# Multi-query causal attention with null key, output projection, layer norm and residual

A Trainium2 kernel in Tile, and a series of changes to it. Each change is traced through the code, then its result is given.

The kernel normalizes 64 batches of 128 tokens, projects queries in groups of four batches and keys and values per batch, and runs `step(n)` for n from -6 to 62 with several batches in flight. TensorE forms scores and value sums in PSUM, ScalarE takes exponentials, VectorE reduces and transposes 32×32 blocks, and GpSimd adds bias and scales. For most batches `blocks_T` transposes the weights in `S[b]` into the single `sb` slot, and `blocks_move` sends those blocks by DMA to the key-major buffer `aTb`, which `values` multiplies with the value rows. Batches 62 and 63 fill that buffer through `attn_T_pe`, and from batch 56 on a second buffer serves the odd batches. Tracked dependencies between accesses, and slot releases that wait for all accessors of a tile, order the engines and the DMAs.

## The inputs

The reference program's inputs, by name, type and shape:

~~~text
x: float32 [64, 128, 512]
fside_16xSxS_0: float32 [16, 128, 128]
cond_64: float32 [64, 64]
mask_BxS_bk0: bool [64, 128]
L0_cond_g_in: float32 [512]
L0_cond_null_attn_bias: float32 [16]
L0_cond_Wq: float32 [512, 1024]
L0_cond_Wkv: float32 [512, 128]
L0_cond_Wo: float32 [1024, 512]
L0_cond_g_out: float32 [512]
~~~

## The kernel

This version passes the check below.

~~~python
from contextlib import ExitStack
import concourse.bass as bass
import concourse.tile as tile
from concourse import mybir
from concourse.masks import make_identity
from concourse._compat import with_exitstack
FP = mybir.dt.float32
U8 = mybir.dt.uint8
AF = mybir.ActivationFunctionType
ALU = mybir.AluOpType
AX = mybir.AxisListType
PSUM = bass.MemoryType.PSUM
@with_exitstack
def kernel_body(
    ctx: ExitStack,
    tc: tile.TileContext,
    x: bass.AP,
    attn_bias: bass.AP,
    cond: bass.AP,
    mask: bass.AP,
    g_in: bass.AP,
    null_bias: bass.AP,
    w_q: bass.AP,
    w_kv: bass.AP,
    w_o: bass.AP,
    g_out: bass.AP,
    out: bass.AP,
):
    nc = tc.nc
    B, N, DIM = x.shape
    H = attn_bias.shape[0]
    DH = w_kv.shape[1] // 2
    P = 128
    KC = DIM // P
    NC = H // 2
    HC = NC // 2
    GB = 4
    NG = B // GB
    TOK = GB * N
    KVN = 2 * DH + H
    Q = 32
    NQ = P // Q
    NF = NC // 2
    R8 = 2 * NF
    NL = DH
    ROW = 1 + NL + N + 1
    LK, UK = slice(1, 1 + NL), slice(1 + NL, 1 + NL + N)
    assert NQ == GB and NQ == KC
    EPS = 1e-5
    NEG = -1.0e38
    XB = 3
    assert N == P and DH == 64 and TOK == 512
    ctx.enter_context(tc.manual_schedule())
    const = ctx.enter_context(tc.tile_pool(name="const", bufs=1))
    ps_s = ctx.enter_context(tc.tile_pool(name="ps_s", bufs=1, space=PSUM))
    ps_q = ctx.enter_context(tc.tile_pool(name="ps_q", bufs=1, space=PSUM))
    ps_y = ctx.enter_context(tc.tile_pool(name="ps_y", bufs=1, space=PSUM))
    ps_w = ctx.enter_context(tc.tile_pool(name="ps_w", bufs=2, space=PSUM))
    xp = ctx.enter_context(tc.tile_pool(name="xp", bufs=XB))
    rp = ctx.enter_context(tc.tile_pool(name="rp", bufs=2))
    xs, res, m8s = {}, {}, {}
    def load_x(m):
        g, t = divmod(m, GB)
        xs[m] = xp.tile([P, DIM], FP, tag="x", name=f"x_{m}")
        if g < 2:
            nc.sync.dma_start(out=xs[m], in_=x[m])
        else:
            nc.sync.dma_start(
                out=xs[m], in_=x[g * GB : (g + 1) * GB, t * Q : (t + 1) * Q, :]
            )
    def load_res(b):
        res[b] = rp.tile([P, DIM], FP, tag="res", name=f"res_{b}")
        nc.sync.dma_start(out=res[b], in_=x[b])
    gp = ctx.enter_context(tc.tile_pool(name="gp", bufs=2))
    def loads_late(n):
        if 1 <= n and not plain(n - 1):
            load_res(n - 1)
        if 0 <= n and plain(n):
            load_res(n)
        for m in (n + 13, n + 14):
            if m < B and (m > 2 * GB + 2) == (m == n + 14):
                load_x(m)
    def load_mask(g):
        m8s[g] = gp.tile([P, TOK], U8, tag="m8", name=f"m8_{g}")
        nc.sync.dma_start(
            out=m8s[g],
            in_=mask[g * GB : (g + 1) * GB].rearrange("b n -> (b n)").partition_broadcast(P),
        )
    wq = const.tile([P, KC, H * DH], FP, name="wq")
    gin = const.tile([P, KC], FP, name="gin")
    gin8 = const.tile([P, KC], FP, name="gin8")
    wkv = const.tile([P, KC, KVN], FP, name="wkv")
    nkb = const.tile([P, DH], FP, name="nkb")
    nvb = const.tile([P, DH], FP, name="nvb")
    nv2 = const.tile([P, 1], FP, name="nv2")
    nbh = const.tile([P, H], FP, name="nbh")
    biasp = const.tile([P, R8, NL + N], FP, name="biasp")
    wo = const.tile([P, NC, DIM], FP, name="wo")
    gob = const.tile([P, DIM], FP, name="gob")
    wq_r = w_q.rearrange("(kc p) f -> p kc f", p=P)
    for m in range(XB):
        load_x(m)
    xs[XB] = rp.tile([P, DIM], FP, tag="res", name=f"x_{XB}")
    nc.sync.dma_start(out=xs[XB], in_=x[XB])
    nc.scalar.dma_start(out=gin, in_=g_in.rearrange("(kc p) -> p kc", p=P))
    for kc in (2, 0):
        nc.scalar.dma_start(out=wq[:, kc, :], in_=wq_r[:, kc, :])
    for kc in (3, 1):
        nc.sync.dma_start(out=wq[:, kc, :], in_=wq_r[:, kc, :])
    nc.sync.dma_start(out=nkb, in_=cond[0].partition_broadcast(P))
    nc.sync.dma_start(
        out=wkv[:, :, 0 : 2 * DH], in_=w_kv.rearrange("(kc p) f -> p kc f", p=P)
    )
    def load_second():
        nc.sync.dma_start(out=nbh, in_=null_bias.partition_broadcast(P))
        nc.sync.dma_start(out=nvb, in_=cond[1].partition_broadcast(P))
        load_mask(0)
        for m in (4, 5, 6):
            load_x(m)
        load_bias(1)
        for r in range(2):
            nc.sync.dma_start(
                out=nv2[r * DH : (r + 1) * DH, :], in_=cond[1].unsqueeze(1)
            )
    def load_bias(u):
        rows = slice(u * DH, (u + 1) * DH)
        bias_r = attn_bias.rearrange("(u f r) i j -> u r i f j", u=2, r=2)[u]
        for r in range(2):
            rf = slice(r * NF, (r + 1) * NF)
            nc.sync.dma_start(out=biasp[rows, rf, 0:NL], in_=bias_r[r, 0:DH, :, 0:NL])
            nc.sync.dma_start(out=biasp[rows, rf, NL:], in_=bias_r[r, DH:N])
    def causal(u):
        rows = slice(0, P if u else DH)
        for keys, base in ((slice(0, NL), -DH * u), (slice(NL, NL + N), DH - DH * u)):
            nc.gpsimd.affine_select(
                biasp[rows, :, keys],
                biasp[rows, :, keys],
                pattern=[[0, R8], [-1, keys.stop - keys.start]],
                compare_op=ALU.is_ge,
                fill=NEG,
                base=base,
                channel_multiplier=1,
            )
    def load_late():
        nc.sync.dma_start(out=wo, in_=w_o.rearrange("(c p) e -> p c e", p=P))
        nc.sync.dma_start(out=gob, in_=g_out.partition_broadcast(P))
    ident = const.tile([P, P], FP, name="ident")
    make_identity(nc, ident)
    nhalf = const.tile([P, 1], FP, name="nhalf")
    nc.gpsimd.memset(nhalf, -0.5)
    nc.gpsimd.memset(biasp[0:DH], 0.0)
    warm = const.tile([P, 1], FP, name="warm")
    nc.scalar.activation(warm, nhalf, AF.Exp)
    aTb = const.tile([P, 6, R8, Q], FP, name="aTb")
    vnb = const.tile([P, DH + H], FP, name="vnb")
    sp = ctx.enter_context(tc.tile_pool(name="sp", bufs=2))
    bp = ctx.enter_context(tc.tile_pool(name="bp", bufs=2))
    hp = ctx.enter_context(tc.tile_pool(name="hp", bufs=2))
    small = ctx.enter_context(tc.tile_pool(name="small", bufs=4))
    dp = ctx.enter_context(tc.tile_pool(name="dp", bufs=2, space=bass.MemoryType.DRAM))
    xT, qT, kT, vs, nv, mneg = {}, {}, {}, {}, {}, {}
    stats = {}
    def norm_stats(m):
        st = small.tile([P, 6], FP, tag="st", name=f"st_{m}")
        nc.vector.bn_stats(st, xs[m])
        mv = small.tile([P, 2], FP, tag="mv", name=f"mv_{m}")
        nc.vector.bn_aggr(mv, st)
        rstd = small.tile([P, 1], FP, tag="rstd", name=f"rstd_{m}")
        nc.vector.tensor_scalar(rstd, mv[:, 1:2], EPS, None, ALU.add)
        nc.gpsimd.tensor_tensor(rstd, rstd, nhalf, ALU.pow)
        stats[m] = mv, rstd
    def norm_apply(m):
        mv, rstd = stats.pop(m)
        xm = xs[m]
        if m < GB:
            nc.vector.tensor_scalar(
                xm, xm, mv[:, 0:1], rstd, ALU.subtract, ALU.mult
            )
        else:
            nmr = small.tile([P, 1], FP, tag="nmr", name=f"nmr_{m}")
            nc.vector.tensor_scalar(nmr, mv[:, 0:1], rstd, -1.0, ALU.mult, ALU.mult)
            nc.scalar.activation(xm, xm, AF.Identity, bias=nmr, scale=rstd)
    def norm_T(m):
        g, t = divmod(m, GB)
        if t == 0:
            xT[g] = gp.tile([P, GB, KC, N], FP, tag="xT", name=f"xT_{g}")
        xh = xs.pop(m)
        pt = ps_w.tile([P, KC, P], FP, tag="w", name=f"pxT_{m}")
        for kc in range(KC):
            nc.tensor.transpose(pt[:, kc, :], xh[:, kc * P : (kc + 1) * P], ident)
        nc.scalar.copy(xT[g][:, t], pt)
    xbs = {}
    def tokens_T(m):
        g, t = divmod(m, GB)
        if t == 0:
            xbs[g] = hp.tile([P, NQ, KC, NQ, Q], FP, tag="xb", name=f"xb_{g}", bufs=1)
        nc.vector.transpose(
            xbs[g][:, :, :, t, :].rearrange("p j c q -> p c j q"),
            xs.pop(m).rearrange("p (c j k) -> p c j k", c=KC, k=Q),
        )
    xds = {}
    def tokens_out(g):
        xds[g] = dp.tile([P, NQ, KC * NQ * Q], FP, tag="xd", name=f"xd_{g}")
        nc.sync.dma_start(
            out=xds[g], in_=xbs.pop(g).rearrange("p j c t q -> p j (c t q)")
        )
    def tokens_in(g):
        xT[g] = gp.tile([P, GB, KC, N], FP, tag="xT", name=f"xT_{g}")
        xd = xds.pop(g).rearrange("(i p) j e -> j p i e", p=Q)
        for j in range(NQ):
            nc.sync.dma_start(
                out=xT[g][j * Q : (j + 1) * Q].rearrange("p i c n -> p i (c n)"),
                in_=xd[j],
            )
    ktok = {}
    def kv_mm(m, pkv=None):
        g, t = divmod(m, GB)
        if pkv is None:
            pkv = ps_w.tile([P, KVN], FP, tag="w", name=f"pkv_{m}")
        for kc in range(KC):
            nc.tensor.matmul(
                pkv,
                xT[g][:, t, kc, :],
                wkv[:, kc, :],
                start=(kc == 0),
                stop=(kc == KC - 1),
            )
        return pkv
    def kv_out(m, pkv):
        g, t = divmod(m, GB)
        k = bp.tile([P, 2, DH], FP, tag="ktok", name=f"ktok_{m}")
        nc.vector.tensor_copy(k, pkv[:, 0:DH].unsqueeze(1).broadcast_to([P, 2, DH]))
        ktok[m] = k
        if t == 0:
            vs[g] = hp.tile([P, GB, DH + H], FP, tag="vs", name=f"vs_{g}", bufs=3)
        nc.vector.tensor_tensor(vs[g][:, t, :], pkv[:, DH:], vnb, ALU.add)
    def nulls_move(g, ts):
        if ts.start == 0:
            nv[g] = hp.tile([P, GB, DH + H], FP, tag="nv", name=f"nv_{g}")
        lo, hi = slice(0, DH), slice(DH, P)
        n1, n0 = slice(DH, DH + R8), slice(DH + R8, DH + H)
        nc.scalar.copy(nv[g][lo, ts, n1], vs[g][lo, ts, n0])
        nc.scalar.copy(nv[g][hi, ts, n0], vs[g][hi, ts, n1])
        nc.sync.dma_start(
            out=nv[g][hi, ts, 0 : DH + R8], in_=vs[g][lo, ts, 0 : DH + R8]
        )
        nc.sync.dma_start(out=nv[g][lo, ts, n0], in_=vs[g][hi, ts, n0])
    def k_T(m, pk=None):
        if pk is None:
            pk = ps_w.tile([P, N], FP, tag="w", name=f"pkT_{m}")
        nc.tensor.transpose(pk, ktok.pop(m).rearrange("p r d -> p (r d)"), ident)
        return pk
    def kT_out(m, pk):
        kT[m] = hp.tile([P, N], FP, tag="kT", name=f"kT_{m}", bufs=6)
        nc.vector.tensor_copy(kT[m], pk)
    HK, HT, HF = KC // 2, TOK // 2, H * DH // 2
    lo_k, hi_k = slice(0, HK), slice(HK, KC)
    lo_t, hi_t = slice(0, HT), slice(HT, TOK)
    wS = const.tile([P, 3, HK, HF], FP, name="wS")
    a11, a12 = wq[:, lo_k, 0:HF], wq[:, hi_k, 0:HF]
    a21, a22 = wq[:, lo_k, HF:], wq[:, hi_k, HF:]
    s1, s2, s4 = (wS[:, i] for i in range(3))
    s3 = a21
    xS, prod, kept = {}, {}, {}
    def q_tile(g):
        qT[g] = gp.tile([P, NF, GB, 2, 2, DH], FP, tag="qT", name=f"qT_{g}")
    def q_part(g, c, lo=0, hi=GB):
        return qT[g][:, c % NF, lo:hi, :, c // NF, :]
    def q_plain(g, c):
        if c == 0:
            q_tile(g)
        pq = ps_q.tile([P, TOK], FP, tag="ac"[c % 2], name=f"pq_{g}_{c}")
        for kc in (2, 0, 3, 1):
            nc.tensor.matmul(
                pq,
                wq[:, kc, c * P : (c + 1) * P],
                xT[g][:, :, kc, :],
                start=(kc == 2),
                stop=(kc == 1),
            )
        nc.scalar.copy(
            q_part(g, c), pq.rearrange("p (t h i) -> p t h i", t=GB, h=2)
        )
    def weight_sums():
        nc.vector.tensor_tensor(s1, a21, a22, ALU.add)
        nc.vector.tensor_tensor(s2, s1, a11, ALU.subtract)
        nc.vector.tensor_tensor(s4, a12, s2, ALU.subtract)
    def weight_sum_3():
        nc.gpsimd.tensor_tensor(s3, a11, a21, ALU.subtract)
    def token_sum(g, k):
        xS[g, k] = gp.tile([P, GB // 2, HK, N], FP, tag=f"xS{k}", name=f"xS{k}_{g}", bufs=1)
        lo, hi = xT[g][:, 0 : GB // 2], xT[g][:, GB // 2 :]
        b11, b12 = lo[:, :, lo_k], hi[:, :, lo_k]
        b21, b22 = lo[:, :, hi_k], hi[:, :, hi_k]
        p, m = {
            1: (b12, b11),
            2: (b22, xS.get((g, 1))),
            3: (b22, b12),
            4: (b21, xS.get((g, 2))),
        }[k]
        nc.gpsimd.tensor_tensor(xS[g, k], p, m, ALU.subtract)
    def product(g, f, k, pool, tag, start=True):
        if start:
            prod[tag] = pool.tile([P, HT], FP, tag=tag, name=f"p{tag}_{g}_{f}_{k}")
        lo, hi = xT[g][:, 0 : GB // 2], xT[g][:, GB // 2 :]
        t1, t2, t3, t4 = (xS.get((g, i)) for i in range(1, 5))
        w, t = {
            1: (a11, lo[:, :, lo_k]),
            2: (a12, lo[:, :, hi_k]),
            3: (s4, hi[:, :, hi_k]),
            4: (a22, t4),
            5: (s1, t1),
            6: (s2, t2),
            7: (s3, t3),
        }[k]
        for kc in range(HK):
            nc.tensor.matmul(
                prod[tag],
                w[:, kc, f * P : (f + 1) * P],
                t[:, :, kc, :],
                start=(start and kc == 0),
                stop=(kc == HK - 1),
                skip_group_check=not start,
            )
    def keep(tag, name):
        kept[name] = bp.tile([P, HT], FP, tag=f"k{name}", name=f"k{name}", bufs=1)
        nc.scalar.copy(kept[name], prod[tag])
    def q_out(g, c, toks, tag, name=None):
        lo = toks.start // N
        o = q_part(g, c, lo, lo + 2)
        p = prod[tag].rearrange("p (t h i) -> p t h i", t=2, h=2)
        if name is None:
            nc.scalar.copy(o, p)
        else:
            k = kept.pop(name).rearrange("p (t h i) -> p t h i", t=2, h=2)
            nc.vector.tensor_tensor(o, p, k, ALU.add)
    S, nmax, rsum = {}, {}, {}
    def mask_neg(g):
        mneg[g] = gp.tile([P, GB, NL + N], FP, tag="mneg", name=f"mneg_{g}", bufs=1)
        m8 = m8s.pop(g).rearrange("p (t j) -> p t j", t=GB)
        for keys, m in ((slice(0, NL), m8[:, :, 0:NL]), (slice(NL, NL + N), m8)):
            nc.vector.tensor_scalar(
                mneg[g][:, :, keys], m, 0.0, NEG, ALU.is_equal, ALU.mult
            )
    def bias_add(b):
        g, t = divmod(b, GB)
        S[b] = sp.tile([P, R8, ROW], FP, tag="s", name=f"s_{b}")
        nc.gpsimd.tensor_tensor(
            S[b][:, :, 1 : ROW - 1],
            biasp,
            mneg[g][:, t].unsqueeze(1).broadcast_to([P, R8, NL + N]),
            ALU.add,
        )
    def null_copy(b):
        g, t = divmod(b, GB)
        nc.gpsimd.tensor_copy(
            S[b][:, :, 0 : ROW : ROW - 1],
            nv[g][:, t, DH:].rearrange("p (k e) -> p e k", k=2),
        )
    KEYS = LK, UK
    WITH_NULL = slice(0, 1 + NL), slice(1 + NL, ROW)
    def scores(b, hf):
        g, t = divmod(b, GB)
        nk = N if hf == 1 else NL
        ps = ps_s.tile([P, 2, NF, N], FP, tag="s", name=f"ps_{b}_{hf}")
        pv = ps.rearrange("p r f j -> p r (f j)")[:, :, 0 : NF * nk].rearrange(
            "p r (f j) -> p r f j", f=NF
        )
        for f in range(NF):
            for r in range(2):
                rows = slice(r * DH, (r + 1) * DH)
                for u in range(2):
                    nc.tensor.matmul(
                        pv[u * DH : (u + 1) * DH, r, f, :],
                        qT[g][rows, f, t, hf, u],
                        kT[b][rows, 0:nk],
                        start=True,
                        stop=True,
                    )
        pss[b, hf] = pv
    pss = {}
    def scores_add(b, hf):
        sv = S[b][:, :, KEYS[hf]].rearrange("p (r f) j -> p r f j", r=2)
        nc.vector.tensor_tensor(sv, pss.pop((b, hf)), sv, ALU.add)
    def scores_max(b, hf):
        if hf == 0:
            nmax[b] = small.tile([P, 2, R8], FP, tag="nmax", name=f"nmax_{b}")
        nc.vector.tensor_reduce(
            nmax[b][:, hf], S[b][:, :, WITH_NULL[hf]], AX.X, ALU.max, negate=True
        )
    def exps(b, hf, lo=0, hi=R8):
        if hf == 0 and lo == 0:
            rsum[b] = small.tile([P, 2, R8], FP, tag="rsum", name=f"rsum_{b}")
        for k in range(lo, hi):
            row = S[b][:, k, WITH_NULL[hf]]
            nc.scalar.activation(
                row,
                row,
                AF.Exp,
                bias=nmax[b][:, hf, k : k + 1],
                accum_out=rsum[b][:, hf, k : k + 1],
            )
    def exps_half(b, hf):
        exps(b, hf)
        rinv(b, hf)
        scale(b, hf)
    rinvs = {}
    def rinv(b, hf):
        rinvs[b, hf] = small.tile([P, R8], FP, tag="rinv", name=f"rinv_{b}_{hf}")
        nc.vector.reciprocal(rinvs[b, hf], rsum[b][:, hf])
    def scale(b, hf):
        sv = S[b][:, :, KEYS[hf]]
        nc.gpsimd.tensor_tensor(
            sv,
            sv,
            rinvs.pop((b, hf)).unsqueeze(2).broadcast_to([P, R8, sv.shape[2]]),
            ALU.mult,
        )
    oT, ys = {}, {}
    sbs = {}
    B2 = B - 8
    aTbs = [aTb]
    def second_aTb():
        aTb2 = hp.tile([P, 6, R8, Q], FP, tag="xb", name="aTb2", bufs=1)
        nc.gpsimd.memset(aTb2, 0.0)
        aTbs.append(aTb2)
    def aT_of(b):
        return aTbs[b % 2 if b >= B2 else 0]
    def blocks_T(b):
        sb = hp.tile([P, 6, R8, Q], FP, tag="sb", name=f"sb_{b}", bufs=1)
        nc.vector.transpose(
            sb.rearrange("p j e q -> p e j q"),
            S[b][:, :, 1 : ROW - 1].rearrange("p e (j k) -> p e j k", k=Q),
        )
        sbs[b] = sb
    def blocks_move(b, take=None):
        sb = sbs[b] if take == 0 else sbs.pop(b)
        count = 0
        for u in range(2):
            for i in range(2):
                src = slice((2 * u + i) * Q, (2 * u + i + 1) * Q)
                for j in range(3 + i):
                    count += 1
                    if take is not None and count % 2 != take:
                        continue
                    dst = slice(j * Q, (j + 1) * Q)
                    jL = j - 2 * u
                    jU, iU = 2 + j, 2 + 2 * u + i
                    if 0 <= jL <= i:
                        js, is_ = slice(jL, jU + 1, jU - jL), slice(i, iU + 1, iU - i)
                    else:
                        js, is_ = slice(jU, jU + 1), slice(iU, iU + 1)
                    queue = nc.scalar if take == 1 else nc.sync
                    queue.dma_start(
                        out=aT_of(b)[dst, is_].rearrange("p s e q -> p s (e q)"),
                        in_=sb[src, js].rearrange("p s e q -> p s (e q)"),
                    )
    def attn_T_pe(b):
        for r in range(2):
            rf = slice(r * NF, (r + 1) * NF)
            pt = ps_q.tile([P, NF, N], FP, tag="ac"[r], name=f"paT_{b}_{r}")
            for f in range(NF):
                nc.tensor.transpose(pt[:, f, :], S[b][:, r * NF + f, UK], ident)
            to = aT_of(b)[:, 2:, rf, :].rearrange("p s f q -> p f s q")
            pt = pt.rearrange("p f (s q) -> p f s q", q=Q)
            if r == 0:
                nc.vector.tensor_copy(to, pt)
            else:
                nc.scalar.copy(to, pt)
        pt = ps_q.tile([P, R8, DH], FP, tag="a", name=f"paL_{b}")
        for k in range(R8):
            for u in range(2):
                rows = slice(u * DH, (u + 1) * DH)
                nc.tensor.matmul(
                    pt[rows, k, :],
                    S[b][rows, k, LK],
                    ident[rows, rows],
                    start=True,
                    stop=True,
                )
        nc.vector.tensor_copy(
            aT_of(b)[:, 0:2].rearrange("p s e q -> p e s q"),
            pt.rearrange("p e (s q) -> p e s q", q=Q),
        )
    pos = {}
    def value_mm(b, u, half, keys, vals, slots, start=True):
        for r in range(2):
            nc.tensor.matmul(
                pos[b][u][r * DH : (r + 1) * DH, half],
                vals[keys, b % GB, 0:DH],
                aT_of(b)[keys, slots, r * NF : (r + 1) * NF],
                start=start,
                stop=True,
                skip_group_check=not start,
            )
    lo, hi = slice(0, DH), slice(DH, P)
    def values(b, split):
        g = b // GB
        oT[b] = bp.tile([P, NC, N], FP, tag="oT", name=f"oT_{b}")
        pos[b] = [
            ps_w.tile([P, 2, 2, NF, Q], FP, tag="w", name=f"po_{b}_{u}")
            for u in range(2)
        ]
        value_mm(b, 0, 0, lo, vs[g], slice(0, 2))
        value_mm(b, 1, 0, hi, nv[g], slice(0, 2))
        if split:
            value_mm(b, 0, 1, lo, vs[g], slice(2, 4))
            value_mm(b, 1, 1, hi, vs[g], slice(4, 6))
            done = small.tile([P, 1], FP, tag="done", name=f"done_{b}")
            nc.vector.tensor_copy(done, pos[b][1][:, 1, 0, 0, 0:1])
        else:
            value_mm(b, 0, 1, slice(0, P), vs[g], slice(2, 4))
            value_mm(b, 1, 1, slice(0, P), vs[g], slice(4, 6))
    def values_end(b, split):
        g = b // GB
        if split:
            value_mm(b, 1, 1, lo, vs[g], slice(4, 6), start=False)
            value_mm(b, 0, 1, hi, vs[g], slice(2, 4), start=False)
        po = pos.pop(b)
        for u in range(2):
            nc.scalar.activation(
                oT[b][:, u * NF : (u + 1) * NF, :].rearrange(
                    "p f (s q) -> p s f q", q=Q
                ),
                po[u].rearrange("p h i f q -> p (h i) f q"),
                AF.Identity,
                bias=nv2,
            )
    def out_mm(b):
        py = ps_w.tile([P, DIM], FP, tag="w", name=f"py_{b}")
        for c in range(NC):
            nc.tensor.matmul(
                py, oT[b][:, c, :], wo[:, c, :], start=(c == 0), stop=(c == NC - 1)
            )
        ys[b] = py
    HE = DIM // 2
    P_LAST = B - 7
    lo_e, hi_e = slice(0, HE), slice(HE, DIM)
    lo_c, hi_c = slice(0, HC), slice(HC, NC)
    wT = const.tile([P, 4, HC, HE], FP, name="wT")
    e11, e12 = wo[:, lo_c, lo_e], wo[:, lo_c, hi_e]
    e21, e22 = wo[:, hi_c, lo_e], wo[:, hi_c, hi_e]
    yS = {}
    def paired(p):
        return 1 <= p <= P_LAST and p % 2 == 1
    def plain(b):
        return not (paired(b) or paired(b - 1))
    def out_weight_sum(k):
        p, m = ((e12, e11), (e22, wT[:, 0]), (e22, e12), (e21, wT[:, 1]))[k]
        nc.gpsimd.tensor_tensor(wT[:, k], p, m, ALU.subtract)
    def out_sums(p):
        yS[p] = bp.tile([P, HC, N], FP, tag="yS", name=f"yS_{p}", bufs=1)
        h11, h12 = oT[p][:, lo_c], oT[p][:, hi_c]
        h21, h22 = oT[p + 1][:, lo_c], oT[p + 1][:, hi_c]
        nc.gpsimd.tensor_tensor(yS[p], h21, h22, ALU.add)
        nc.gpsimd.tensor_tensor(h21, h11, h21, ALU.subtract)
        nc.gpsimd.tensor_tensor(h11, yS[p], h11, ALU.subtract)
        nc.gpsimd.tensor_tensor(h12, h12, h11, ALU.subtract)
    def out_product(p, k, pool, tag, start=True):
        key = "y" + tag
        if start:
            prod[key] = pool.tile([P, HE], FP, tag=tag, name=f"py{tag}_{p}_{k}")
        a, b = oT[p], oT[p + 1] if p + 1 in oT else None
        h, w = {
            1: lambda: (a[:, lo_c], e11),
            2: lambda: (a[:, hi_c], e21),
            3: lambda: (a[:, hi_c], e22),
            4: lambda: (b[:, hi_c], wT[:, 3]),
            5: lambda: (yS[p], wT[:, 0]),
            6: lambda: (a[:, lo_c], wT[:, 1]),
            7: lambda: (b[:, lo_c], wT[:, 2]),
        }[k]()
        for c in range(HC):
            nc.tensor.matmul(
                prod[key],
                h[:, c, :],
                w[:, c, :],
                start=(start and c == 0),
                stop=(c == HC - 1),
                skip_group_check=not start,
            )
    def out_keep(tag, name, slot):
        kept[name] = bp.tile([P, HE], FP, tag=f"k{slot}", name=f"k{name}", bufs=1)
        if name == "yu2":
            nc.vector.tensor_copy(kept[name], prod["y" + tag])
        else:
            nc.scalar.copy(kept[name], prod["y" + tag])
    def out_part(b, e, tag, name=None):
        if b not in ys:
            ys[b] = hp.tile([P, DIM], FP, tag="y", name=f"y_{b}", bufs=3)
        o = ys[b][:, lo_e if e == 0 else hi_e]
        if name is None:
            nc.scalar.copy(o, prod["y" + tag])
        else:
            nc.vector.tensor_tensor(o, prod["y" + tag], kept.pop(name), ALU.add)
    yn = {}
    def pair_stats(b):
        st = small.tile([P, 6], FP, tag="st", name=f"sto_{b}")
        nc.vector.bn_stats(st, ys[b])
        mv = small.tile([P, 2], FP, tag="mvo", name=f"mvo_{b}")
        nc.vector.bn_aggr(mv, st)
        rstd = small.tile([P, 1], FP, tag="rstdo", name=f"rstdo_{b}")
        nc.vector.tensor_scalar(rstd, mv[:, 1:2], EPS, None, ALU.add)
        yn[b] = mv, rstd
    def pair_pow(b):
        nc.gpsimd.tensor_tensor(yn[b][1], yn[b][1], nhalf, ALU.pow)
    def pair_norm(b):
        mv, rstd = yn.pop(b)
        nmr = small.tile([P, 1], FP, tag="nmro", name=f"nmro_{b}")
        nc.vector.tensor_scalar(nmr, mv[:, 0:1], rstd, -1.0, ALU.mult, ALU.mult)
        yn[b] = ps_y.tile([P, DIM], FP, tag="Y", name=f"yn_{b}")
        nc.scalar.activation(yn[b], ys[b], AF.Identity, bias=nmr, scale=rstd)
    def pair_residual(b):
        z = yn.pop(b)
        nc.vector.tensor_tensor(z, z, gob, ALU.mult)
        nc.vector.tensor_tensor(ys[b], z, res.pop(b), ALU.add)
    def out_stats(b):
        st = small.tile([P, 6], FP, tag="st", name=f"sto_{b}")
        nc.vector.bn_stats(st, ys[b])
        mv = small.tile([P, 2], FP, tag="mvo", name=f"mvo_{b}")
        nc.vector.bn_aggr(mv, st)
        rstd = small.tile([P, 1], FP, tag="rstdo", name=f"rstdo_{b}")
        nc.vector.tensor_scalar(rstd, mv[:, 1:2], EPS, None, ALU.add)
        nc.gpsimd.tensor_tensor(rstd, rstd, nhalf, ALU.pow)
        y = hp.tile([P, DIM], FP, tag="y", name=f"y_{b}", bufs=3)
        nc.vector.scalar_tensor_tensor(
            y, ys.pop(b), mv[:, 0:1], gob, ALU.subtract, ALU.mult
        )
        if b == B - 1:
            nc.vector.scalar_tensor_tensor(y, y, rstd, res.pop(b), ALU.mult, ALU.add)
        else:
            yr[b] = y, rstd
        ys[b] = y
    yr = {}
    def residual(b):
        y, rstd = yr.pop(b)
        nc.scalar.activation(y, y, AF.Copy, scale=rstd)
        nc.gpsimd.tensor_tensor(y, y, res.pop(b), ALU.add)
    def store(b):
        nc.sync.dma_start(out=out[b], in_=ys.pop(b))
    def weights_q(kc):
        if kc < 2:
            nc.vector.tensor_scalar(
                wq[:, kc, :], wq[:, kc, :], gin8[:, kc : kc + 1], None, ALU.mult
            )
        else:
            nc.scalar.activation(
                wq[:, kc, :], wq[:, kc, :], AF.Copy, scale=gin8[:, kc : kc + 1]
            )
    prods = {}
    def null_order(out, heads):
        for u in range(2):
            nc.vector.tensor_copy(
                out[:, (1 - u) * R8 : (2 - u) * R8].rearrange("p (r f) -> p r f", r=2),
                heads[:, u * R8 : (u + 1) * R8].rearrange("p (f r) -> p r f", r=2),
            )
    def weights_kv_prod(kc):
        prods[kc] = sp.tile([P, H, DH], FP, tag="s", name=f"prod_{kc}")
        nc.gpsimd.tensor_tensor(
            prods[kc],
            wq[:, kc, :].rearrange("p (h d) -> p h d", d=DH),
            nkb.unsqueeze(1).broadcast_to([P, H, DH]),
            ALU.mult,
        )
    def weights_kv(kc):
        nc.vector.tensor_scalar(
            wkv[:, kc, 0 : 2 * DH], wkv[:, kc, 0 : 2 * DH], gin[:, kc : kc + 1], None, ALU.mult
        )
        nq = small.tile([P, H], FP, tag="nq", name=f"nq_{kc}")
        nc.vector.tensor_reduce(nq, prods.pop(kc), AX.X, ALU.add)
        null_order(wkv[:, kc, 2 * DH :], nq)
    def step(n):
        def ok(b, end=B):
            return 0 <= b < end
        qg, part = divmod(n + 6, GB)
        mkv, mk, mb = n + 6, n + 5, n + 11
        mns = [m for m in (n + 10, n + 12) if ok(m) and (m >= 2 * GB) == (m == n + 12)]
        q, f = ok(qg, NG), part
        last_g, last_f = divmod(n + 5, GB)
        fast, last = q and qg > 0, 0 < last_g < NG
        p12, p4, p5673 = n - 1, n - 3, n - 2
        first, third, second = paired(p12), paired(p4), paired(p5673)
        one = ok(n - 1) and plain(n - 1)
        fill = n <= 0
        soft = ok(n + 1) and not fill
        if part == 0 and ok(qg + 1, NG) and n + 6 >= 0:
            load_mask(qg + 1)
        if second:
            out_sums(p5673)
        elif ok(n + 2) and n >= 0:
            bias_add(n + 2)
            null_copy(n + 2)
        if third:
            pair_pow(p4)
        for m in mns:
            norm_stats(m)
        if fast and f == 0 and fill:
            for k in range(1, 5):
                token_sum(qg, k)
            if n == -2:
                weight_sum_3()
        if n == -4:
            bias_add(0)
            bias_add(1)
        if ok(n + 2) and n < 0:
            null_copy(n + 2)
        if third:
            out_product(p4, 4, ps_y, "X", start=False)
        if one:
            out_mm(n - 1)
            out_stats(n - 1)
        if fast:
            if f == 0:
                q_tile(qg)
            if n % 2:
                product(qg, f, 2, ps_w, "w")
        if last:
            product(last_g, last_f, 4, ps_q, "a", start=False)
        if soft:
            exps(n + 1, 0, 0, 4)
        if third:
            out_part(p4 + 1, 0, "X")
        if last:
            q_out(last_g, HC + last_f, lo_t, "a")
            product(last_g, last_f, 3, ps_q, "c", start=False)
            q_out(last_g, last_f, hi_t, "c", "u2")
        if third:
            pair_stats(p4 + 1)
        if 2 * GB <= mb < B:
            tokens_T(mb)
            if (mb + 1) % GB == 0:
                tokens_out(mb // GB)
        if (n + 7) % GB == 0 and 2 <= (n + 7) // GB < NG:
            tokens_in((n + 7) // GB)
        if soft:
            exps(n + 1, 0, 4)
            rinv(n + 1, 0)
            scale(n + 1, 0)
        if third:
            pair_pow(p4 + 1)
        if fast and f == 0 and not fill:
            for k in range(1, 3):
                token_sum(qg, k)
        if second and ok(n + 2):
            bias_add(n + 2)
            null_copy(n + 2)
        if ok(n + 1) and fill:
            exps_half(n + 1, 0)
        if part == 3 and ok(n + 3):
            nulls_move((n + 3) // GB, slice(0, GB - 1))
        if part == 0 and ok(n + 2):
            nulls_move((n + 2) // GB, slice(GB - 1, GB))
        if first:
            out_product(p12, 1, ps_y, "X")
        if fast and n % 2 == 0:
            product(qg, f, 2, ps_w, "w")
        elif q and not fast:
            q_plain(qg, 2 * f)
        if soft:
            exps(n + 1, 1, 0, 2)
        if third:
            pair_norm(p4)
            pair_residual(p4)
        if second:
            out_product(p5673, 5, ps_y, "Y")
            out_keep("Y", "yp5", "u3")
        if first:
            out_keep("X", "yp1", "p1")
            out_product(p12, 2, ps_w, "w")
            out_part(p12, 0, "w", "yp1")
        if soft:
            exps(n + 1, 1, 2, 4)
        if soft and not second:
            exps(n + 1, 1, 4, 6)
        if fast:
            product(qg, f, 1, ps_q, "a")
            keep("a", "p1")
            if n == 0:
                blocks_move(0, take=1)
            q_out(qg, f, lo_t, "w", "p1")
        if soft and not second:
            exps(n + 1, 1, 6)
            rinv(n + 1, 1)
            scale(n + 1, 1)
        if third:
            pair_norm(p4 + 1)
        if second:
            out_product(p5673, 6, ps_y, "X", start=False)
            out_keep("X", "yu2", "yu2")
        if soft and second:
            exps(n + 1, 1, 4)
            rinv(n + 1, 1)
            scale(n + 1, 1)
        for m in mns:
            norm_apply(m)
        if fast and f == 0 and not fill:
            for k in range(3, 5):
                token_sum(qg, k)
        if fast:
            product(qg, f, 5, ps_q, "c")
        if second:
            out_product(p5673, 7, ps_y, "X", start=False)
            out_part(p5673 + 1, 1, "X", "yp5")
            out_product(p5673, 3, ps_y, "Y", start=False)
            if part == 3 and q:
                mask_neg(qg)
            out_part(p5673, 1, "Y", "yu2")
        if ok(n + 1) and fill:
            exps(n + 1, 1)
        if one:
            residual(n - 1)
        if ok(n + 2):
            scores(n + 2, 0)
            scores_add(n + 2, 0)
            if ok(n + 1) and fill:
                rinv(n + 1, 1)
                scale(n + 1, 1)
        if n == B - 2:
            attn_T_pe(n)
        split = ok(n + 2)
        if ok(n):
            values(n, split)
        if third:
            pair_residual(p4 + 1)
        if soft and n + 1 < B - 2:
            blocks_T(n + 1)
        if ok(n + 2):
            scores_max(n + 2, 0)
        if n == 0:
            blocks_T(1)
        if not ok(n) and fast:
            product(qg, f, 6, ps_q, "a", start=False)
            keep("a", "u2")
        if ok(n + 2):
            scores(n + 2, 1)
            scores_add(n + 2, 1)
            scores_max(n + 2, 1)
        if ok(n):
            values_end(n, split)
        if n + 1 in sbs:
            blocks_move(n + 1)
        if fast and ok(n):
            product(qg, f, 6, ps_q, "a", start=False)
            keep("a", "u2")
        elif q and not fast:
            q_plain(qg, 2 * f + 1)
        if n + 10 < 2 * GB:
            norm_T(n + 10)
        if ok(mkv) and mkv >= GB - 1:
            pk = ps_w.tile([P, KVN + N], FP, tag="w", name=f"pk_{mkv}")
            k_T(mk, pk[:, KVN:])
            kv_mm(mkv, pk[:, 0:KVN])
        if one:
            store(n - 1)
        if third:
            store(p4)
            store(p4 + 1)
        loads_late(n)
        if fast:
            product(qg, f, 7, ps_q, "a", start=False)
            keep("a", "u3")
            q_out(qg, HC + f, hi_t, "c", "u3")
        if second:
            pair_stats(p5673)
        if ok(mkv) and mkv >= GB - 1:
            kT_out(mk, pk[:, KVN:])
            kv_out(mkv, pk[:, 0:KVN])
        if ok(mk) and not ok(mkv):
            kT_out(mk, k_T(mk))
        if n == -1:
            blocks_T(0)
            blocks_move(0, take=0)
        if 0 <= n < 4:
            out_weight_sum(n)
        if n == B2 - 2:
            second_aTb()
        if n == -4:
            for m in range(GB - 1):
                kv_out(m, kv_mm(m))
                if m:
                    kT_out(m - 1, k_T(m - 1))
        if part == 3 and 0 < qg < NG and not second:
            mask_neg(qg)
    def keep_busy(k):
        pb = ps_s.tile([P, P], FP, tag="s", name="busy")
        for _ in range(k):
            nc.tensor.matmul(pb, ident, ident, start=True, stop=True)
    nc.vector.tensor_scalar(gin8, gin, DH**-0.5, None, ALU.mult)
    norm_stats(0)
    norm_stats(1)
    norm_apply(0)
    norm_T(0)
    norm_stats(2)
    norm_apply(1)
    norm_T(1)
    norm_stats(3)
    norm_apply(2)
    norm_T(2)
    keep_busy(8)
    norm_apply(3)
    norm_T(3)
    keep_busy(10)
    load_second()
    weights_q(2)
    weights_q(0)
    weights_q(3)
    weights_q(1)
    nc.gpsimd.memset(aTb, 0.0)
    for kc in range(2):
        weights_kv_prod(kc)
    nc.vector.tensor_scalar(vnb[:, 0:DH], nvb, -1.0, None, ALU.mult)
    null_order(vnb[:, DH:], nbh)
    causal(1)
    load_bias(0)
    for n in range(-6, B - 1):
        step(n)
        if n == -6:
            for kc in range(2):
                weights_kv(kc)
            for kc in range(2, KC):
                weights_kv_prod(kc)
            load_late()
        if n == -5:
            for kc in range(2, KC):
                weights_kv(kc)
            causal(0)
            mask_neg(0)
            weight_sums()
    load_res(B - 1)
    attn_T_pe(B - 1)
    values(B - 1, False)
    values_end(B - 1, False)
    out_mm(B - 2)
    out_stats(B - 2)
    residual(B - 2)
    store(B - 2)
    out_mm(B - 1)
    out_stats(B - 1)
    store(B - 1)
_INS = [
    "x",
    "fside_16xSxS_0",
    "cond_64",
    "mask_BxS_bk0",
    "L0_cond_g_in",
    "L0_cond_null_attn_bias",
    "L0_cond_Wq",
    "L0_cond_Wkv",
    "L0_cond_Wo",
    "L0_cond_g_out",
]
_OUTS = [((64, 128, 512), "float32")]
def kernel(**inputs):
    import numpy as _np
    import concourse.bacc as _bacc
    import concourse.tile as _tile
    from concourse import mybir as _mybir
    from concourse.bass_utils import run_bass_kernel_spmd as _run
    nc = _bacc.Bacc("TRN2", target_bir_lowering=False, num_devices=1)
    arrays, args = {}, []
    for name in _INS:
        a = _np.ascontiguousarray(inputs[name])
        arrays[f"in_{name}_dram"] = a
        args.append(nc.dram_tensor(f"in_{name}_dram", a.shape, _mybir.dt.from_np(a.dtype), kind="ExternalInput").ap())
    for i, (shape, dtype) in enumerate(_OUTS):
        dt = _mybir.dt.from_np(_np.dtype(dtype))
        args.append(nc.dram_tensor(f"out_{i}_dram", shape, dt, kind="ExternalOutput").ap())
    with _tile.TileContext(nc) as tc:
        kernel_body(tc, *args)
    r = _run(nc, [arrays], core_ids=[0])
    got = tuple(r.results[0][f"out_{i}_dram"] for i in range(len(_OUTS)))
    return got[0]
~~~

## The check

Each version is built for the chip and then run in the instruction-level simulator with its race detector on. The run must end, and the outputs must be finite and agree with the reference within bounds. A version can fail by a data race (a PSUM bank conflict among them), a semaphore race, a deadlock, NaN or inf, wrong values, a read of memory that it has not written, or a refusal by the build. The simulator fills memory that was never written with NaN and refuses most reads of bytes that still belong to an earlier tile. Tile gives a tile its slot at its first write; tiles of one tag take their slots in the order in which the code first writes them, while other ready work may be reordered; a deadlock over slots is found when the kernel is built.

## Change 1, to the kernel above

~~~diff
--- before.py
+++ after.py
@@ -367,16 +367,27 @@
             "p r (f j) -> p r f j", f=NF
         )
         for f in range(NF):
-            for r in range(2):
-                rows = slice(r * DH, (r + 1) * DH)
-                for u in range(2):
+            if hf == 1:
+                for r in range(2):
+                    rows = slice(r * DH, (r + 1) * DH)
                     nc.tensor.matmul(
-                        pv[u * DH : (u + 1) * DH, r, f, :],
-                        qT[g][rows, f, t, hf, u],
-                        kT[b][rows, 0:nk],
+                        pv[:, r, f, :],
+                        qT[g][rows, f, t, 1].rearrange("p u i -> p (u i)"),
+                        kT[b][rows, :],
                         start=True,
                         stop=True,
                     )
+            else:
+                for r in range(2):
+                    rows = slice(r * DH, (r + 1) * DH)
+                    for u in range(2):
+                        nc.tensor.matmul(
+                            pv[u * DH : (u + 1) * DH, r, f, :],
+                            qT[g][rows, f, t, 0, u],
+                            kT[b][rows, 0:NL],
+                            start=True,
+                            stop=True,
+                        )
         pss[b, hf] = pv
     pss = {}
     def scores_add(b, hf):
@@ -482,41 +493,29 @@
             aT_of(b)[:, 0:2].rearrange("p s e q -> p e s q"),
             pt.rearrange("p e (s q) -> p e s q", q=Q),
         )
-    pos = {}
-    def value_mm(b, u, half, keys, vals, slots, start=True):
-        for r in range(2):
-            nc.tensor.matmul(
-                pos[b][u][r * DH : (r + 1) * DH, half],
-                vals[keys, b % GB, 0:DH],
-                aT_of(b)[keys, slots, r * NF : (r + 1) * NF],
-                start=start,
-                stop=True,
-                skip_group_check=not start,
-            )
-    lo, hi = slice(0, DH), slice(DH, P)
-    def values(b, split):
-        g = b // GB
+    def values(b):
+        g, t = divmod(b, GB)
         oT[b] = bp.tile([P, NC, N], FP, tag="oT", name=f"oT_{b}")
-        pos[b] = [
+        po = [
             ps_w.tile([P, 2, 2, NF, Q], FP, tag="w", name=f"po_{b}_{u}")
             for u in range(2)
         ]
-        value_mm(b, 0, 0, lo, vs[g], slice(0, 2))
-        value_mm(b, 1, 0, hi, nv[g], slice(0, 2))
-        if split:
-            value_mm(b, 0, 1, lo, vs[g], slice(2, 4))
-            value_mm(b, 1, 1, hi, vs[g], slice(4, 6))
-            done = small.tile([P, 1], FP, tag="done", name=f"done_{b}")
-            nc.vector.tensor_copy(done, pos[b][1][:, 1, 0, 0, 0:1])
-        else:
-            value_mm(b, 0, 1, slice(0, P), vs[g], slice(2, 4))
-            value_mm(b, 1, 1, slice(0, P), vs[g], slice(4, 6))
-    def values_end(b, split):
-        g = b // GB
-        if split:
-            value_mm(b, 1, 1, lo, vs[g], slice(4, 6), start=False)
-            value_mm(b, 0, 1, hi, vs[g], slice(2, 4), start=False)
-        po = pos.pop(b)
+        lo, hi = slice(0, DH), slice(DH, P)
+        parts = [
+            (0, 0, lo, vs[g][lo, t, 0:DH], slice(0, 2)),
+            (1, 0, hi, nv[g][hi, t, 0:DH], slice(0, 2)),
+            (0, 1, slice(0, P), vs[g][:, t, 0:DH], slice(2, 4)),
+            (1, 1, slice(0, P), vs[g][:, t, 0:DH], slice(4, 6)),
+        ]
+        for u, half, rows, vals, slots in parts:
+            for r in range(2):
+                nc.tensor.matmul(
+                    po[u][r * DH : (r + 1) * DH, half],
+                    vals,
+                    aT_of(b)[rows, slots, r * NF : (r + 1) * NF],
+                    start=True,
+                    stop=True,
+                )
         for u in range(2):
             nc.scalar.activation(
                 oT[b][:, u * NF : (u + 1) * NF, :].rearrange(
@@ -815,11 +814,6 @@
             if ok(n + 1) and fill:
                 rinv(n + 1, 1)
                 scale(n + 1, 1)
-        if n == B - 2:
-            attn_T_pe(n)
-        split = ok(n + 2)
-        if ok(n):
-            values(n, split)
         if third:
             pair_residual(p4 + 1)
         if soft and n + 1 < B - 2:
@@ -828,17 +822,19 @@
             scores_max(n + 2, 0)
         if n == 0:
             blocks_T(1)
-        if not ok(n) and fast:
+        if n == B - 2:
+            attn_T_pe(n)
+        if ok(n):
+            values(n)
+        elif fast:
             product(qg, f, 6, ps_q, "a", start=False)
             keep("a", "u2")
+        if n + 1 in sbs:
+            blocks_move(n + 1)
         if ok(n + 2):
             scores(n + 2, 1)
             scores_add(n + 2, 1)
             scores_max(n + 2, 1)
-        if ok(n):
-            values_end(n, split)
-        if n + 1 in sbs:
-            blocks_move(n + 1)
         if fast and ok(n):
             product(qg, f, 6, ps_q, "a", start=False)
             keep("a", "u2")
@@ -928,8 +924,7 @@
             weight_sums()
     load_res(B - 1)
     attn_T_pe(B - 1)
-    values(B - 1, False)
-    values_end(B - 1, False)
+    values(B - 1)
     out_mm(B - 2)
     out_stats(B - 2)
     residual(B - 2)
~~~

The change gives the `hf == 1` scores one 128-partition matmul per `r`, folds `values_end` and its split accumulation into `values`, and runs `blocks_move(n + 1)` before `scores(n + 2, 1)`. Two things are to be checked: whether every `aTb` block read by the full-height matmuls in `values` holds that batch's weights or zero, and whether the flattened `u i` axis of `qT` matches the partitions of `pv`.

`blocks_move` has 14 transfers per batch: for each `u`, three with `i = 0` and four with `i = 1`. The half-1 matmuls read slots 2:4 and 4:6 on all 128 partitions. Of these blocks, only slots 2 and 4 at partitions 96:128 get no transfer, and `nc.gpsimd.memset(aTb, 0.0)`, or the memset in `second_aTb`, leaves them zero. Batch 0 receives seven even counts in step -1 and seven odd ones in step 0, above `values(0)`. In step 0 `blocks_T(1)` stands above `blocks_move(n + 1)`, which follows `values(n)` and waits for its reads of `aTb`. `attn_T_pe` writes all slots for batches 62 and 63. Every block read is current or zero.

`q_part` indexes `u` by `c // NF`, followed by 64 values of `i`, so `"p u i -> p (u i)"` puts a query at column 64u + i. A stationary column becomes that output partition, the row that `pv[u * DH : (u + 1) * DH, r, f, :]` and `biasp` use.

Each value matmul is its own group; the Trainium skill's PSUM page says `first_mm` clears bits, not data, so half 0 survives half 1 in its bank.

Verdict: it passes the check.

Result: the version passed the check.

## Change 2, on top of change 1

~~~diff
--- before.py
+++ after.py
@@ -451,9 +451,6 @@
             for i in range(2):
                 src = slice((2 * u + i) * Q, (2 * u + i + 1) * Q)
                 for j in range(3 + i):
-                    count += 1
-                    if take is not None and count % 2 != take:
-                        continue
                     dst = slice(j * Q, (j + 1) * Q)
                     jL = j - 2 * u
                     jU, iU = 2 + j, 2 + 2 * u + i
~~~

The change removes the count filter from `blocks_move`, so both calls for batch 0, `take=0` and `take=1`, issue every block transfer. Two things are to be checked: whether the `take=1` transfers read `sb_0` before `blocks_T(1)` takes its slot, and whether both sets of writes to `aTb` carry the same data and land before `values(0)` reads it.

`blocks_move(0, take=0)` at the end of step -1 now issues 14 transfers on `nc.sync` and keeps `sbs[0]`. In step 0, where `qg` is 1 and `fast` holds, `blocks_move(0, take=1)` issues 14 more on `nc.scalar` and pops the entry. The `sb` tag has `bufs=1`, so `sb_1` gets the slot only after `sb_0` is released, and the release depends on all 28 transfers. The `take=1` call stands above `blocks_T(1)`, and all that it waits on, such as `blocks_T(0)` and the transfers of step -1, is written before it. Its reads therefore end before the slot changes hands, without a circle.

No line writes `sb_0` after `blocks_T(0)`, and both calls compute the same `src`, `js`, `dst` and `is_` for each `u`, `i`, `j`. The second write of a block carries the bytes of the first. Two queues give no order between them, but the tracked write-after-write dependency does. `values(0)` comes later in step 0 and waits for the completion of both sets. Other batches pass `take=None`, which already issued all 14 transfers on `nc.sync`.

Verdict: it passes the check.

Result: the version passed the check.

## Change 3, on top of change 1

~~~diff
--- before.py
+++ after.py
@@ -461,8 +461,7 @@
                         js, is_ = slice(jL, jU + 1, jU - jL), slice(i, iU + 1, iU - i)
                     else:
                         js, is_ = slice(jU, jU + 1), slice(iU, iU + 1)
-                    queue = nc.scalar if take == 1 else nc.sync
-                    queue.dma_start(
+                    nc.sync.dma_start(
                         out=aT_of(b)[dst, is_].rearrange("p s e q -> p s (e q)"),
                         in_=sb[src, js].rearrange("p s e q -> p s (e q)"),
                     )
~~~

The change issues all transfers of `blocks_move` on `nc.sync`, including those of `take=1` that went out on `nc.scalar`. Two things are to be checked: whether the `take=1` transfers, at their new place in the `nc.sync` order, wait on nothing that is itself behind them, and whether all blocks of `sb_0` land in `aTb` before `values(0)` reads them.

The `take=1` call stands in the `if fast:` block of step 0. Ahead of it on `nc.sync` in that step is `tokens_out(2)`, since `mb` is 11 and (11 + 1) % 4 is 0. That DMA waits for `tokens_T(11)`, a VectorE transpose written just above it, whose input `norm_apply(11)` finished in step -1. The `take=1` transfers themselves wait on `blocks_T(0)` of step -1 and on the memset of `aTb`. `blocks_T(1)`, `blocks_move(1)` and the loads of `loads_late(0)` are all written after them. `blocks_T(1)` waits for them to release the one `sb` slot, and they do not wait for it. The chain runs one way, so the queue moves on.

`count` runs from 1 to 14: `take=0` sends the seven even counts, `take=1` the seven odd ones, to disjoint blocks. Both calls precede `values(0)` in the code. The matmuls depend on each transfer's completion semaphore; the Trainium skill's "DMA: Bandwidth & Descriptors" page says the full 16 means all data landed. All 14 transfers are in place when the matmuls read.

Verdict: it passes the check.

Result: the version passed the check.

## Change 4, on top of change 2

~~~diff
--- before.py
+++ after.py
@@ -342,9 +342,13 @@
             nc.vector.tensor_scalar(
                 mneg[g][:, :, keys], m, 0.0, NEG, ALU.is_equal, ALU.mult
             )
+    B3 = B - 6
     def bias_add(b):
         g, t = divmod(b, GB)
-        S[b] = sp.tile([P, R8, ROW], FP, tag="s", name=f"s_{b}")
+        if b == B3 + 1:
+            S[b] = gp.tile([P, R8, ROW], FP, tag="xT", name=f"s_{b}")
+        else:
+            S[b] = sp.tile([P, R8, ROW], FP, tag="s", name=f"s_{b}")
         nc.gpsimd.tensor_tensor(
             S[b][:, :, 1 : ROW - 1],
             biasp,
@@ -429,6 +433,7 @@
         )
     oT, ys = {}, {}
     sbs = {}
+    sb2 = []
     B2 = B - 8
     aTbs = [aTb]
     def second_aTb():
@@ -444,9 +449,8 @@
             S[b][:, :, 1 : ROW - 1].rearrange("p e (j k) -> p e j k", k=Q),
         )
         sbs[b] = sb
-    def blocks_move(b, take=None):
-        sb = sbs[b] if take == 0 else sbs.pop(b)
-        count = 0
+    def blocks_move(b):
+        sb = sbs.pop(b)
         for u in range(2):
             for i in range(2):
                 src = slice((2 * u + i) * Q, (2 * u + i + 1) * Q)
@@ -458,8 +462,7 @@
                         js, is_ = slice(jL, jU + 1, jU - jL), slice(i, iU + 1, iU - i)
                     else:
                         js, is_ = slice(jU, jU + 1), slice(iU, iU + 1)
-                    queue = nc.scalar if take == 1 else nc.sync
-                    queue.dma_start(
+                    nc.sync.dma_start(
                         out=aT_of(b)[dst, is_].rearrange("p s e q -> p s (e q)"),
                         in_=sb[src, js].rearrange("p s e q -> p s (e q)"),
                     )
@@ -771,8 +774,6 @@
         if fast:
             product(qg, f, 1, ps_q, "a")
             keep("a", "p1")
-            if n == 0:
-                blocks_move(0, take=1)
             q_out(qg, f, lo_t, "w", "p1")
         if soft and not second:
             exps(n + 1, 1, 6)
@@ -817,8 +818,6 @@
             blocks_T(n + 1)
         if ok(n + 2):
             scores_max(n + 2, 0)
-        if n == 0:
-            blocks_T(1)
         if n == B - 2:
             attn_T_pe(n)
         if ok(n):
@@ -860,9 +859,9 @@
             kv_out(mkv, pk[:, 0:KVN])
         if ok(mk) and not ok(mkv):
             kT_out(mk, k_T(mk))
-        if n == -1:
-            blocks_T(0)
-            blocks_move(0, take=0)
+        if ok(n + 1) and fill:
+            blocks_T(n + 1)
+            blocks_move(n + 1)
         if 0 <= n < 4:
             out_weight_sum(n)
         if n == B2 - 2:
~~~

The change places `S[B3 + 1]` in the `xT` slots of `gp`, drops `take`, and runs `blocks_T` and `blocks_move` for batches 0 and 1 late in their fill steps. Two things are to be checked: whether the last reads of `xT_14` precede the first write of `s_59`, and whether `blocks_move(1)` writes `aTb` only after `values(0)` has read it.

The `xT` tag has two slots of 4·4·128 fp32, 8192 bytes per partition, and `s_59` needs 8·194·4 = 6208. The last tiles before it are `xT_14` and `xT_15`, the latter first written by `tokens_in(15)` in step 53. Key and value matmuls read `xT_14` up to `kv_mm(59)` in step 53, and the last query product on it is `product(last_g, last_f, 3, ps_q, "c", start=False)` with n + 5 = 59, step 54. `bias_add(59)` runs in step 57, under `if second and ok(n + 2):`, because 55 is paired. Its slot is free by then, while `xT_15` keeps the other one, and no later `xT` tile follows.

`values(0)` stands in the middle of step 0, and `blocks_T(1)` with `blocks_move(1)` stands after `kv_out`. The 14 transfers write `aTb` after the reads they must wait for, and `values(1)` follows in step 1. At `if n + 1 in sbs:` in step 0 batch 1 has no entry, so it is moved once. `bias_add(3)`, which takes the slot of `S[1]`, comes in step 1, after `blocks_T(1)`.

Verdict: it passes the check.

Result: the version passed the check.
